# A change to a kernel

A Trainium2 kernel in raw Bass. Each change is traced through the code before it is run; then its result is given, and at the end why.

## The inputs

From the reference program:

~~~python
kernel_name = 'mk_cond_seq_d2_seqx_r4_060ba0'
~~~

The reference program's inputs, by name, type and shape:

~~~text
x: float32 [4, 512, 256]
cond_2048: float32 [4, 512]
mask_BxS_ff1: float32 [4, 512]
mask_BxS_ik0: int32 [4, 512]
L0_cond_norm_w: float32 [256]
L0_cond_norm_b: float32 [256]
L0_cond_q_w: float32 [256, 256]
L0_cond_q_b: float32 [256]
L0_cond_k_w: float32 [256, 256]
L0_cond_k_b: float32 [256]
L0_cond_v_w: float32 [256, 256]
L0_cond_v_b: float32 [256]
L0_cond_emb_w: float32 [512, 512]
L0_cond_emb_b: float32 [512]
L0_cond_sb_norm_w: float32 [256]
L0_cond_sb_norm_b: float32 [256]
L0_cond_out_w: float32 [256, 256]
L0_cond_out_b: float32 [256]
L1_cond_norm_scale: float32 [256]
L1_cond_norm_bias: float32 [256]
L1_cond_Wq: float32 [256, 256]
L1_cond_bq: float32 [256]
L1_cond_Wk: float32 [256, 256]
L1_cond_bk: float32 [256]
L1_cond_Wv: float32 [256, 256]
L1_cond_bv: float32 [256]
L1_cond_film_emb_W: float32 [512, 512]
L1_cond_film_emb_b: float32 [512]
L1_cond_film_norm_scale: float32 [256]
L1_cond_film_norm_bias: float32 [256]
L1_cond_film_out_W: float32 [256, 256]
L1_cond_film_out_b: float32 [256]
~~~

## The kernel

This version passes the check below. Parts that the changes do not touch are left out, as marked.

~~~python
import concourse.bass as bass
from concourse import mybir
from contextlib import ExitStack
F32 = mybir.dt.float32
F32R = mybir.dt.float32r
BF16 = mybir.dt.bfloat16
I32 = mybir.dt.int32
ALU = mybir.AluOpType
ACT = mybir.ActivationFunctionType
AX = mybir.AxisListType
P = 128
LN_EPS = 1e-5
MASK_PENALTY = 1e6
HIDDEN_KEY = -1e30
RSQRT_GUESS = 1597463007.0
NEWTON_STEPS = 3
ROW_MASK = 64
ROW_MAX = 96
ROWS_SCORE = 96
ROWS_SHIFTED = 98
PLACES = {
    0: [[], [("v", 0)], [("ln_next", 0)], [("v", 1), ("ye", 3)]],
# ... lines 23 to 38 left out
NEXT = ("zt", "qk", "ln_next", "z_next")
OWN = ("v", "c", "ye", "yt")
PREPARE = ("w_late", "film_rows", "film_turn", "bias_rows", "bias_turn")
NO_PRODUCT = ("w_late", "ye", "hi_a", "hi_c", "k1e", "k1n", "ln_a", "ln_b", "ln_c", "ln_next", "z_a", "z_b", "z_c", "z_next", "softmax_q")
WITH_PRODUCT = [piece for k in range(16) for place in PLACES[k] for piece in place if piece[0] not in NO_PRODUCT]
BANK = {piece: i % 2 for i, piece in enumerate(WITH_PRODUCT)}
def film_seq_kernel(nc, x, cond_2048, mask_BxS_ff1, mask_BxS_ik0,
# ... lines 46 to 49 left out
    B, T, D = x.shape
    E = cond_2048.shape[1]
    H, DH = 16, 16
    TT = T // P
    KC = D // P
    EC = E // P
    HG = 4
    G = H // HG
    PV_PLACE = 2
    M_HEAD = 32
    LEAD = 6
    assert T == 512 and D == H * DH == 256 and B == 4 and 2 * D == E
    ctx = ExitStack()
    with ctx:
        def sb(name, shape, dt=F32, scope=ctx):
            return scope.enter_context(nc.sbuf_tensor(name, shape, dt))
        def sem(name):
            return ctx.enter_context(nc.semaphore(name))
# ... lines 68 to 84 left out
        x_in = sb("x_in", [P, TT, D])
# ... lines 86 to 99 left out
        yt_sb = sb("yt_sb", [P, T])
# ... lines 101 to 108 left out
        ln = {n: dict(stats=sb(f"stats_{n}", [P, TT, 6]), sum=sb(f"sum_{n}", [P, TT, 2]),
                      diff=sb(f"diff_{n}", [P, TT]), mean=sb(f"mean_{n}", [P, TT]),
                      var=sb(f"var_{n}", [P, TT]), nhalf=sb(f"nhalf_{n}", [P, TT]), y=sb(f"rstd_{n}", [P, TT]),
                      t=sb(f"newton_{n}", [P, TT])) for n in ("next", "last")}
        s_ps, m_ps, y_ps, w_ps = [
            [ctx.enter_context(nc.psum_tensor(f"{name}_ps{i}", [P, T], F32)) for i in range(count)]
            for name, count in (("s", 2), ("m", 3), ("y", 1), ("w", 2))]
        M_COUNT = H * TT
        M_BANK = [i % 3 for i in range(M_COUNT - 1)] + [1]
        M_AGO = [next(a for a in range(1, M_COUNT) if M_BANK[i - a] == M_BANK[i]) for i in range(M_COUNT)]
        VW = DH + 1
# ... lines 120 to 127 left out
        PER = {}
        def batch_sem(name, per):
            s = sem(name)
            PER[name] = per
            return s
        def at(name, b, n):
            return PER[name] * b + n
        S = {name: batch_sem(name, per) for name, per in dict(
# ... lines 136 to 179 left out
        yk = sb("yk", [P, TT, D])
        zn = sb("zn", [P, TT, D])
        x_res = sb("x_res", [P, TT, D])
        film_u = sb("film_u", [P, T])
        at_hi = sb("at_hi", [P, KC, T], F32R)
        at_lo = sb("at_lo", [P, KC, T], F32R)
        q1 = sb("q1_sb", [P, TT, D])
        v1 = sb("v1_sb", [P, TT, D])
        k1 = sb("k1_sb", [P, KC, T])
        film_h = k1
# ... lines 190 to 192 left out
        EB = 16
        CD = 24
        MC = 40
        fcols = cols[:, FW0:FW0 + 8].rearrange("p (l w c) -> p l w c", l=2, w=2)
        def scale_col(w, c):
            n = NW0 if w in (Q0, K0, V0) else NW1
            return cols[:, n + c:n + c + 1]
        def raw(w, c):
            return wperm[:, w, c, :] if w in (Q0, K0) else wraw[:, w, c, :] if w == V0 else wraw_late[:, w - K1, c, :]
        def tiles(ap):
            return ap.rearrange("(t p) d -> p t d", p=P)
        def regroup(ap):
            return ap.rearrange("p (g h d) -> p g d h", g=G, h=HG)
        FILM_STEPS = 11
        block = ctx.enter_context(nc.Block())
        def batch_of(name, n, b, first, last):
            if name in PREPARE:
                return b if first else None
            if name in NEXT or (name == "c" and n == 0):
                return None if last else b + 1
            if name in OWN and not (name in ("ye", "yt") and n == G - 1):
                return b
            return None if first else b - 1
        def pieces(k, place, b, first, last):
            for name, n in PLACES[k][place]:
                bb = batch_of(name, n, b, first, last)
                if bb is not None:
                    yield name, n, bb
        LAST_ONLY = [(name, n) for k in range(H) for place in PLACES[k] for name, n in place
                     if name not in NEXT + OWN + PREPARE or (name in ("ye", "yt") and n == G - 1)]
        def batches(eng, step, prepared, tail):
            for k in range(H):
                step(0, k, True, False)
            prepared()
            with eng.Fori(1, B - 1) as b:
                for k in range(H):
                    step(b, k, False, False)
            for k in range(H):
                step(B - 1, k, False, True)
            tail(B - 1)
        @block.sync
        def _(sp):
            def words(ap):
                return ap.bitcast(F32)
            for i, v in enumerate((norm_w0, norm_b0, norm_w1, norm_b1)):
                sp.dma_start(nrows[KC * i:KC * i + KC, :], v.rearrange("(c p) -> c p", p=P)).then_inc(norm_in, 16)
            row = 0
            for v, n in ((film_w0, KC), (film_b0, KC), (film_w1, KC), (film_b1, KC), (emb_b0, EC), (emb_b1, EC)):
                sp.dma_start(vrows[row:row + n, :], v.rearrange("(c p) -> c p", p=P)).then_inc(vec_in, 16)
                row += n
            sp.dma_start(vrows[CD - 8:CD - 8 + B * EC, :], cond_2048.rearrange("b (k p) -> (b k) p", p=P)).then_inc(vec_in, 16)
            sp.dma_start(vrows[MC - 8:MC - 8 + B * TT, :], mask_BxS_ff1.rearrange("b (t p) -> (b t) p", p=P)).then_inc(vec_in, 16)
            sp.dma_start(hrows_i[:, :], mask_BxS_ik0.rearrange("b (t p) -> (b t) p", p=P)).then_inc(vec_in, 16)
            sp.dma_start(wraw[:, V0, :, :], v_w0.rearrange("(c p) n -> p c n", p=P)).then_inc(wv_in, 16)
            for i, w in enumerate((k_w1, q_w1, v_w1, out_w0, out_w1)):
                sp.dma_start(wraw_late[:, i, :, :], w.rearrange("(c p) n -> p c n", p=P)).then_inc(w_late_in, 16)
            for i, w in enumerate((emb_w0, emb_w1)):
                sp.dma_start(embw[:, i, :, :], w.rearrange("(c p) n -> p c n", p=P)).then_inc(emb_in, 16)
            for i, v in enumerate((out_b0, out_b1)):
                sp.dma_start(outb[:, i, :], v.rearrange("(a n) -> a n", a=1).broadcast_to([P, D])).then_inc(outb_in, 16)
            def fill_group(b, g):
                mc, part = g // 2, slice(64 * (g % 2), 64 * (g % 2) + 64)
                for stack, i, order in ((qs[g], 0, (qk_hi, qk_hi, qk_lo, qk_lo)),
                                        (ks[g], 1, (qk_hi, qk_lo, qk_hi, qk_lo))):
                    for r, src in enumerate(order):
                        sp.dma_start(words(stack[DH * r:DH * r + DH, :, :]), words(src[part, i, mc, :]))\
                          .then_inc(fill[g], 16)
                for r, src in enumerate((mrow_hi, mrow_lo)):
                    sp.dma_start(words(ks[g][ROW_MASK + r:ROW_MASK + r + 1, :, :]),
                                 words(src[:, :]).unsqueeze(1).broadcast_to([1, HG, T])).then_inc(fill[g], 16)
            def shift_rows(b, g):
                sp.wait_ge(S["c_lo"], at("c_lo", b, g + 1))
                for r, src in enumerate((crow_hi, crow_lo)):
                    dst = qs[g][ROW_MAX + r:ROW_MAX + r + 1, :, :]
                    sp.dma_start(words(dst).rearrange("a h (t p) -> a (h t) p", p=P), words(src[:, :]))\
                      .then_inc(c_in[g % 2], 16)
            def step(b, k, first, last):
                if k in (0, 5, 9, 13) and not (last and k > 0):
                    h = k + LEAD
                    sp.wait_ge(S["m_red"], at("m_red", b, TT * h + 1))
                    if first and k == 0:
                        sp.wait_ge(stack_set, 12)
                    fill_group(*{0: (b, 3), 5: (b + 1, 0), 9: (b + 1, 1), 13: (b + 1, 2)}[k])
                if k in (2, 6, 10):
                    shift_rows(b, (k + 2) // 4)
                if not last and k == 14:
                    shift_rows(b + 1, 0)
            sp.wait_ge(S["mrow_lo"], 1)
            for g in range(3):
                sp.wait_ge(stack_set, 3 * g + 3)
                sp.wait_ge(S["qk_lo"], 2 * (g // 2) + 2)
                fill_group(0, g)
            shift_rows(0, 0)
            def tail(b):
                sp.wait_ge(S["stored"], at("stored", b + 1, 16))
            batches(sp, step, lambda: None, tail)
        def newton(pool, which, name, b):
            t = ln[which]
            s, done = S[name], 0
            def after(ins):
                nonlocal done
                done += 1
                ins.then_inc(s, 1)
                pool.wait_ge(s, at(name, b, done))
            for _ in range(NEWTON_STEPS):
                after(pool.tensor_tensor(t["t"][:, :], t["y"][:, :], t["y"][:, :], ALU.mult))
                after(pool.tensor_tensor(t["t"][:, :], t["t"][:, :], t["nhalf"][:, :], ALU.mult))
                after(pool.tensor_tensor(t["t"][:, :], t["t"][:, :], three_halves[:, :], ALU.add))
                after(pool.tensor_tensor(t["y"][:, :], t["y"][:, :], t["t"][:, :], ALU.mult))
        NEWTON = 4 * NEWTON_STEPS
        STATS = TT + 8
        LN_OF = {"next": ("next", x_in, x_in), "a": ("last", y0, zn), "b": ("last", x_res, zn),
                 "c": ("last", yk, zn)}
        @block.gpsimd
        def _(pool):
# ... lines 308 to 310 left out
                               base=0, pattern=[[-1, P]], channel_multiplier=1).then_inc(ident_set, 1)
            for i, v in enumerate((q_b0, k_b0, v_b0)):
                pool.dma_start(brow[:, i, :], v.rearrange("(a n) -> a n", a=1)).then_inc(bias_in, 16)
            def piece(name, n, b):
                if name.startswith("ln_"):
                    which = name[3:]
                    pool.wait_ge(S[f"bn_{which}"], at(f"bn_{which}", b, STATS))
                    newton(pool, LN_OF[which][0], f"newton_{which}", b)
                    if which == "a":
                        pool.wait_ge(S["res_in"], at("res_in", b, 16))
                        if isinstance(b, int) and b == 0:
                            pool.wait_ge(outb_in, 32)
                        pool.tensor_tensor(x_res[:, :, :], x_res[:, :, :],
                                           outb[:, 0:1, :].broadcast_to([P, TT, D]), ALU.add)\
                            .then_inc(S["res_b"], 1)
                if name == "z_b":
                    pool.wait_ge(S["z_b"], at("z_b", b, 4))
                    pool.tensor_tensor(x_res[:, :, :], x_res[:, :, :],
                                       outb[:, 1:2, :].broadcast_to([P, TT, D]), ALU.add)\
                        .then_inc(S["res_c"], 1)
                if name in ("hi_a", "hi_c"):
                    f = "f" + name[-1]
                    pool.wait_ge(S[f + "_hi"], at(f + "_hi", b, n + 1))
                    pool.tensor_tensor(at_lo[:, n, :], film_h[:, n, :], at_hi[:, n, :].bitcast(F32),
                                       ALU.subtract).then_inc(S[f + "_lo"], 1)
            def step(b, k, first, last):
                for place in range(4):
                    for name, n, bb in pieces(k, place, b, first, last):
                        piece(name, n, bb)
            def tail(b):
                for name, n in LAST_ONLY:
                    piece(name, n, b)
            def stack_rows(g):
                for i, (rows, value) in enumerate(((qs[g][ROW_MASK:ROW_MAX, :, :], 1.0),
                                                   (ks[g][ROW_MASK:ROW_MAX, :, :], 0.0),
                                                   (ks[g][ROW_MAX:ROWS_SHIFTED, :, :], 1.0))):
                    pool.memset(rows.bitcast(F32), value).then_inc(stack_set, 1)
                    pool.wait_ge(stack_set, 3 * g + i + 1)
# ... lines 349 to 371 left out
        def _(act):
            act.dma_start(x_in[:, :, :], tiles(x[0])).then_inc(S["x_in"], 16)
            for i, w in enumerate((q_w0, k_w0)):
                act.dma_start(wraw[:, i, :, :], w.rearrange("(c p) n -> p c n", p=P)).then_inc(wqk_in, 16)
            act.dma_start(mrow[:, :], mask_BxS_ff1[0:1, :]).then_inc(S["mrow_in"], 16)
            def weight_hi(w):
                for c in range(KC):
                    if w in (O0, O1):
                        act.activation(wh[:, w, c, :], raw(w, c), ACT.Copy).then_inc(w_hi_set, 1)
                    else:
                        act.activation(wh[:, w, c, :], raw(w, c), ACT.Copy, scale=scale_col(w, c)).then_inc(w_hi_set, 1)
            act.wait_ge(cols_set, 1)
            for w in (Q0, K0):
                act.wait_ge(perm_set, w + 1)
                weight_hi(w)
            def piece(name, n, b):
                if name not in NO_PRODUCT:
                    w_now = w_ps[BANK[name, n]]
                if name == "zt":
                    if n == 0 and not (isinstance(b, int) and b == 0):
                        act.wait_ge(S["v_mm"], at("v_mm", b - 1, 2))
# ... lines 393 to 412 left out
                elif name in ("film_a", "film_c"):
                    f, layer = "f" + name[-1], 0 if name == "film_a" else 1
                    act.wait_ge(S[f + "_mm"], at(f + "_mm", b, n + 1))
                    if n == 0 and layer == 0:
                        act.wait_ge(S["film_now"], at("film_now", b, 2))
                    if n == 1:
                        act.wait_ge(S[f + "_h"], at(f + "_h", b, 1))
                    for which, func, dst in (("_u", ACT.Identity, film_u[:, :]), ("_t", ACT.Tanh, film_h[:, n, :])):
                        act.activation(dst, w_now[:, :], func, scale=film_now[:, layer, 0, n:n + 1],
                                       bias=film_now[:, layer, 1, n:n + 1]).then_inc(S[f + which], 1)
                elif name in ("hi_a", "hi_c"):
                    f = "f" + name[-1]
                    act.wait_ge(S[f + "_h"], at(f + "_h", b, n + 1))
                    act.activation(at_hi[:, n, :], film_h[:, n, :], ACT.Copy).then_inc(S[f + "_hi"], 1)
                elif name == "z1t":
                    act.wait_ge(S["z1_mm"], at("z1_mm", b, n + 1))
                    act.activation(at_hi[:, n, :], w_now[:, :], ACT.Copy).then_inc(S["z1_hi"], 1)
                elif name == "w_late":
                    act.wait_ge(w_late_in, 80)
# ... lines 432 to 457 left out
            def load_batch(b):
                if not isinstance(b, int) or b > 0:
                    act.wait_ge(S["zt_mm"], at("zt_mm", b - 1, 2))
                act.dma_start(x_in[:, :, :], tiles(x[b])).then_inc(S["x_in"], 16)
            def load_mask(b):
                if not isinstance(b, int) or b > 0:
                    act.wait_ge(fill[G - 1], 160 * b)
                act.dma_start(mrow[:, :], mask_BxS_ff1[bass.ds(b, 1), :]).then_inc(S["mrow_in"], 16)
            def load_last(b):
                act.wait_ge(S["stored"], at("stored", b, 16))
                act.dma_start(x_res[:, :, :], tiles(x[b])).then_inc(S["res_in"], 16)
                act.dma_start(hide[:, :].bitcast(I32), mask_BxS_ik0[bass.ds(b, 1), :].broadcast_to([P, T])).then_inc(S["hide_in"], 16)
            def store(b):
                act.wait_ge(S["oc_set"], at("oc_set", b, 2))
                act.dma_start(tiles(out[b]), x_res[:, :, :]).then_inc(S["stored"], 16)
            def exponentials(b, k, j):
                act.wait_ge(S["s_mm"], at("s_mm", b, HG * k + j + 1))
                if not (isinstance(b, int) and H * b + k < 2):
                    act.wait_ge(S["pv"], at("pv", b, HG * (k - 2) + j + 1))
                act.activation(probs[:, k % 2, j, :], s_ps[j % 2][:, :], ACT.Exp).then_inc(S["exp"], 1)
            def step(b, k, first, last):
                if k == 0:
                    if not last:
                        load_batch(b + 1)
                if k == 1 and not first:
                    load_last(b - 1)
                if k == 2 and not last:
                    load_mask(b + 1)
                for place in range(4):
                    exponentials(b, k, place)
                    for name, n, bb in pieces(k, place, b, first, last):
                        piece(name, n, bb)
                if k == H - 1 and not first:
                    store(b - 1)
            def tail(b):
                load_last(b)
                for name, n in LAST_ONLY:
                    piece(name, n, b)
                store(b)
            piece("zt", 0, 0)
            piece("zt", 1, 0)
# ... lines 499 to 503 left out
            act.wait_ge(cols_set, 2)
            act.activation(cond_t[:, :], cols[:, CD:CD + B * EC], ACT.Tanh, scale=0.5).then_inc(cond_set, 1)
            def prepared():
                act.wait_ge(w_lo_set, 16)
                act.wait_ge(film_set, FILM_STEPS)
                act.wait_ge(bias_set, 10)
                act.sem_inc(S["stored"], 16)
            batches(act, step, prepared, tail)
        @block.vector
        def _(dve):
            nm = nc.vector
            def statistics(which, b, wait):
                scratch, src, _ = LN_OF[which]
                t = ln[scratch]
                s, name, done = S[f"bn_{which}"], f"bn_{which}", 0
                def then(ins):
                    nonlocal done
                    done += 1
                    ins.then_inc(s, 1)
                def settled():
                    dve.wait_ge(s, at(name, b, done))
                wait()
                for i in range(TT):
                    then(dve.bn_stats(t["stats"][:, i, :], src[:, i, :]))
                settled()
                even, odd = t["stats"][:, :, 1:3], t["stats"][:, :, 4:6]
                then(dve.tensor_tensor(t["sum"][:, :, :], even, odd, ALU.add))
                then(dve.tensor_tensor(t["diff"][:, :], even[:, :, 0], odd[:, :, 0], ALU.subtract))
                settled()
                then(dve.tensor_scalar(t["mean"][:, :], t["sum"][:, :, 0], 0.5, None, ALU.mult))
                then(dve.tensor_scalar(t["var"][:, :], t["sum"][:, :, 1], 1.0 / D, LN_EPS, ALU.mult, ALU.add))
                then(dve.scalar_tensor_tensor(t["diff"][:, :], t["diff"][:, :], 0.25, t["diff"][:, :],
                                              ALU.mult, ALU.mult))
                settled()
                then(dve.tensor_tensor(t["var"][:, :], t["var"][:, :], t["diff"][:, :], ALU.add))
                settled()
                then(dve.tensor_scalar(t["nhalf"][:, :], t["var"][:, :], -0.5, None, ALU.mult))
                then(dve.tensor_scalar(t["y"][:, :].bitcast(I32), t["var"][:, :].bitcast(I32), -0.5,
                                       RSQRT_GUESS, ALU.mult, ALU.add))
            def normalise(which, b):
                scratch, src, dst = LN_OF[which]
                t = ln[scratch]
                dve.wait_ge(S[f"newton_{which}"], at(f"newton_{which}", b, NEWTON))
                for i in range(TT):
                    dve.tensor_scalar(dst[:, i, :], src[:, i, :], t["mean"][:, i:i + 1], t["y"][:, i:i + 1],
                                      ALU.subtract, ALU.mult).then_inc(S[f"z_{which}"], 1)
            dve.memset(three_halves[:, :], 1.5).then_inc(ones_set, 1)
            dve.memset(ones_row[:, :].bitcast(F32), 1.0).then_inc(ones_set, 1)
            statistics("next", 0, lambda: dve.wait_ge(S["x_in"], 16))
            dve.wait_ge(cols_mm, 1)
            dve.tensor_copy(cols[:, 0:8], y_ps[0][:, 0:8]).then_inc(cols_set, 1)
            dve.wait_ge(wqk_in, 32)
# ... lines 556 to 564 left out
            def weight_lo(w):
                dve.wait_ge(w_hi_set, 2 * w + 2)
                for c in range(KC):
                    if w in (O0, O1):
                        dve.tensor_tensor(wl[:, w, c, :], raw(w, c), wh[:, w, c, :].bitcast(F32), ALU.subtract)\
                           .then_inc(w_lo_set, 1)
                    else:
                        dve.scalar_tensor_tensor(wl[:, w, c, :], raw(w, c), scale_col(w, c),
                                                 wh[:, w, c, :].bitcast(F32), ALU.mult, ALU.subtract)\
                           .then_inc(w_lo_set, 1)
            def split_bias(dst, rows, ps, done):
                dve.tensor_tensor(rows, ps, rows, ALU.add).then_inc(bias_set, 1)
                dve.wait_ge(bias_set, done + 1)
                dve.tensor_copy(bias_hi[:, dst], rows).then_inc(bias_set, 1)
                dve.wait_ge(bias_set, done + 2)
                dve.tensor_tensor(bias_lo[:, dst], rows, bias_hi[:, dst].bitcast(F32), ALU.subtract)\
                   .then_inc(bias_set, 1)
            weight_lo(Q0)
            weight_lo(K0)
            def piece(name, n, b):
                if name not in NO_PRODUCT:
                    w_now = w_ps[BANK[name, n]]
                if name.startswith("ln_"):
                    which = name[3:]
                    ready = {"next": lambda: dve.wait_ge(S["x_in"], at("x_in", b, 16)),
                             "a": lambda: dve.wait_ge(S["y_set"], at("y_set", b, G)),
                             "b": lambda: dve.wait_ge(S["oa_set"], at("oa_set", b, 2)),
                             "c": lambda: dve.wait_ge(S["y1_set"], at("y1_set", b, 4))}[which]
                    statistics(which, b, ready)
                elif name in ("z_a", "z_b", "z_c", "z_next"):
                    normalise(name[2:], b)
                    if name == "z_a":
                        dve.tensor_copy(film_now[:, :, 0, :].unsqueeze(3), film_s[:, :, :, bass.ds(b, 1)]).then_inc(S["film_now"], 1)
# ... lines 598 to 614 left out
                elif name == "c":
# ... lines 616 to 621 left out
                    dve.tensor_tensor(crow_lo[:, :], w_now[0:HG * TT, 0:P], crow_hi[:, :].bitcast(F32),
                                      ALU.subtract).then_inc(S["c_lo"], 1)
                elif name == "yt":
                    dve.wait_ge(S["yt_mm"], at("yt_mm", b, n + 1))
# ... lines 626 to 630 left out
                    dve.tensor_tensor(dst, heads[:, :, :, 0:DH],
                                      recip[:, :].rearrange("p (t h) -> p t h", h=HG).unsqueeze(3)
                                      .broadcast_to([P, TT, HG, DH]), ALU.mult).then_inc(S["y_set"], 1)
                elif name in ("film_a", "film_c"):
                    f = "f" + name[-1]
                    dve.wait_ge(S[f + "_t"], at(f + "_t", b, n + 1))
                    dve.scalar_tensor_tensor(film_h[:, n, :], film_h[:, n, :], 1.0, film_u[:, :],
                                             ALU.add, ALU.mult).then_inc(S[f + "_h"], 1)
                elif name == "out_a":
                    dve.wait_ge(S["oa_mm"], at("oa_mm", b, n + 1))
                    dve.wait_ge(S["res_b"], at("res_b", b, 1))
                    xr = x_res[:, 2 * n:2 * n + 2, :].rearrange("p t d -> p (t d)")
                    dve.tensor_tensor(xr, w_now[:, :], xr, ALU.add).then_inc(S["oa_set"], 1)
                elif name == "z1t":
                    dve.wait_ge(S["z1_hi"], at("z1_hi", b, n + 1))
                    dve.tensor_tensor(at_lo[:, n, :], w_now[:, :], at_hi[:, n, :].bitcast(F32), ALU.subtract)\
                       .then_inc(S["z1_lo"], 1)
                elif name == "k1":
                    dve.wait_ge(S["k1_mm"], at("k1_mm", b, n + 1))
                    dve.wait_ge(S["hide_set"], at("hide_set", b, 1))
                    dve.scalar_tensor_tensor(k1[:, n, :], w_now[:, :], bias_cols[:, 4 + n:5 + n], hide[:, :],
                                             ALU.add, ALU.add).then_inc(S["k1_b"], 1)
                    dve.wait_ge(S["k1_b"], at("k1_b", b, n + 1))
                    dve.tensor_reduce(k1max[:, n:n + 1], k1[:, n, :], AX.X, ALU.max, negate=True)\
# ... lines 655 to 730 left out
            def mask_row(b):
                dve.wait_ge(S["mrow_in"], at("mrow_in", b, 16))
                dve.tensor_scalar(mrow[:, :], mrow[:, :], -1.0, MASK_PENALTY, ALU.add, ALU.mult)\
                   .then_inc(S["mrow_shift"], 1)
                dve.wait_ge(S["mrow_shift"], at("mrow_shift", b, 1))
                dve.tensor_copy(mrow_hi[:, :], mrow[:, :]).then_inc(S["mrow_hi"], 1)
                dve.wait_ge(S["mrow_hi"], at("mrow_hi", b, 1))
                dve.tensor_tensor(mrow_lo[:, :], mrow[:, :], mrow_hi[:, :].bitcast(F32), ALU.subtract)\
                   .then_inc(S["mrow_lo"], 1)
            def mask_cols(b):
                dve.wait_ge(cols_set, 3)
                if not (isinstance(b, int) and b == 0):
                    dve.wait_ge(S["v_set"], at("v_set", b - 1, 4))
                dve.tensor_copy(mcol_now[:, :], cols[:, bass.ds(b * TT + MC, TT)]).then_inc(S["mcol"], 1)
            def maximum(b, h, t):
                g, j = h // HG, h % HG
                if j == 0 and t == 0 and not (isinstance(b, int) and G * b + g < 2):
                    dve.wait_ge(S["c_mm"], at("c_mm", b, g - 1))
                dve.wait_ge(S["m_mm"], at("m_mm", b, TT * h + t + 1))
                dve.tensor_reduce(negmax[:, g % 2, TT * j + t:TT * j + t + 1], m_ps[M_BANK[TT * h + t]][:, :], AX.X,
                                  ALU.max, negate=True).then_inc(S["m_red"], 1)
            def step(b, k, first, last):
                for place in range(TT):
                    if not (last and k + LEAD >= H):
                        maximum(b + (k + LEAD) // H, (k + LEAD) % H, place)
                    before = (k, place - 1) if place > 0 else (k - 1, TT - 1)
                    if before[0] >= 0:
                        for name, n, bb in pieces(*before, b, first, last):
                            piece(name, n, bb)
            def full_step(b, k, first, last):
                if k == 0:
                    mask_cols(b)
                step(b, k, first, last)
                if k == 3 and not last:
                    mask_row(b + 1)
            def tail(b):
                for name, n in LAST_ONLY:
                    piece(name, n, b)
            dve.wait_ge(bias_mm, 1)
            dve.wait_ge(perm_set, 4)
            bp = bperm[:, :, :].rearrange("a w d -> a (w d)")
            dve.tensor_tensor(bp, m_ps[0][0:1, :], bp, ALU.add).then_inc(bias_set, 1)
            piece("zt", 0, 0)
            piece("zt", 1, 0)
            dve.wait_ge(bias_mm, 2)
            dve.tensor_copy(bias_cols[:, 0:4], m_ps[1][:, 0:4]).then_inc(bias_set, 1)
            mask_row(0)
            for n in range(4):
                piece("qk", n, 0)
            dve.wait_ge(vec_in, 16 * 9)
            dve.tensor_scalar(hrows[:, :], hrows_i[:, :], 1.0, None, ALU.is_equal).then_inc(hid_rows, 1)
            dve.wait_ge(bias_mm, 3)
            split_bias(slice(0, D), brow[:, 2, :], s_ps[0][0:1, 0:D], 2)
# ... lines 784 to 788 left out
            dve.wait_ge(cond_set, 1)
            dve.tensor_scalar(cond_h[:, :], cols[:, CD:CD + B * EC], 0.5, None, ALU.mult).then_inc(cond_set, 1)
            dve.wait_ge(cond_set, 2)
            dve.scalar_tensor_tensor(cond_s[:, :], cond_t[:, :], 1.0, cond_h[:, :], ALU.add, ALU.mult)\
# ... lines 793 to 798 left out
            def prepared():
                dve.wait_ge(bias_mm, 6)
                dve.wait_ge(film_mm, 3)
            batches(dve, full_step, prepared, tail)
        @block.tensor
        def _(pe):
            free = [None, None]
            def split_product(dst, lhs, rhs, extra=None, stop_all=True):
                terms = [(a, c, b2) for c in range(KC) for a, b2 in ((0, 0), (0, 1), (1, 0))]
                for i, (a, c, b2) in enumerate(terms):
                    ins = pe.matmul(dst, lhs[a](c), rhs[b2](c), start=(i == 0),
                                    stop=(i == len(terms) - 1 and extra is None))
                if extra is not None:
                    for i, row in enumerate((bias_hi, bias_lo)):
                        ins = pe.matmul(dst, ones_row[:, :], row[:, extra], start=False, stop=(i == 1))
                return ins
            def shift_product(dst, nb, w_of):
                for c in range(KC):
                    ins = pe.matmul(dst, cols[:, nb + c:nb + c + 1], w_of(c), start=(c == 0), stop=(c == KC - 1))
                ins.then_inc(bias_mm, 1)
            def weights(w, cols_of=slice(0, D)):
                return [lambda c: wh[:, w, c, cols_of], lambda c: wl[:, w, c, cols_of]]
            def tokens(hi, lo, t=None):
                s = slice(0, T) if t is None else slice(P * t, P * t + P)
                return [lambda c: hi[:, c, s], lambda c: lo[:, c, s]]
            def turn(dst, src, c, blocks_of):
                for t in range(TT):
                    ins = pe.transpose(dst[:, P * t:P * t + P], blocks_of(src, t, c), ident[:, :])
                return ins
            token_block = lambda src, t, c: src[:, t, P * c:P * c + P]
            feature_block = lambda src, t, c: src[:, c, P * t:P * t + P]
            def piece(name, n, b):
                if name in NO_PRODUCT:
                    return
                bank = BANK[name, n]
                w_now = w_ps[bank]
                if free[bank] is not None:
                    pe.wait_ge(*free[bank])
                def give(reader, b, n):
                    free[bank] = (S[reader], at(reader, b, n))
                if name == "zt":
                    if n == 0:
                        pe.wait_ge(S["z_next"], at("z_next", b, 4))
                    turn(w_now, x_in, n, token_block).then_inc(S["zt_mm"], 1)
                    give("zt_lo", b, n + 1)
                elif name == "qk":
# ... lines 845 to 851 left out
                elif name == "v":
# ... lines 853 to 855 left out
                    for t in (2 * n, 2 * n + 1):
                        ins = split_product(w_now[:, D * (t % 2):D * (t % 2) + D], tokens(zt_hi, zt_lo, t),
                                            weights(V0), extra=slice(0, D))
                    ins.then_inc(S["v_mm"], 1)
                    give("v_set", b, 2 * n + 2)
                elif name == "c":
                    pe.wait_ge(S["m_red"], at("m_red", b, 16 * n + 16))
                    pe.transpose(w_now[0:HG * TT, 0:P], negmax[:, n % 2, :], ident[:, :]).then_inc(S["c_mm"], 1)
                    give("c_lo", b, n + 1)
                elif name in ("film_a", "film_c"):
                    f = "f" + name[-1]
                    if n == 0:
                        z = "z_" + name[-1]
                        pe.wait_ge(S[z], at(z, b, 4))
                    turn(w_now, zn, n, token_block).then_inc(S[f + "_mm"], 1)
                    give(f + "_t", b, n + 1)
                elif name in ("out_a", "out_c"):
                    f, o, w = "f" + name[-1], "o" + name[-1], O0 if name == "out_a" else O1
                    if n == 0:
                        pe.wait_ge(S[f + "_hi"], at(f + "_hi", b, 2))
                        pe.wait_ge(S[f + "_lo"], at(f + "_lo", b, 2))
                    for t in (2 * n, 2 * n + 1):
                        ins = split_product(w_now[:, D * (t % 2):D * (t % 2) + D], tokens(at_hi, at_lo, t),
                                            weights(w))
                    ins.then_inc(S[o + "_mm"], 1)
                    give(o + "_set", b, n + 1)
                elif name == "z1t":
                    if n == 0:
                        pe.wait_ge(S["z_b"], at("z_b", b, 4))
                    turn(w_now, zn, n, token_block).then_inc(S["z1_mm"], 1)
                    give("z1_lo", b, n + 1)
                elif name == "k1":
                    if n == 0:
                        pe.wait_ge(S["z1_hi"], at("z1_hi", b, 2))
                        pe.wait_ge(S["z1_lo"], at("z1_lo", b, 2))
                    split_product(w_now[:, :], weights(K1, slice(P * n, P * n + P)),
                                  tokens(at_hi, at_lo)).then_inc(S["k1_mm"], 1)
                    give("k1_b", b, n + 1)
                elif name == "qv":
# ... lines 895 to 898 left out
                elif name == "k1t":
                    pe.wait_ge(S["k1_n"], at("k1_n", b, n + 1))
                    turn(w_now, k1, n, feature_block).then_inc(S["kt_mm"], 1)
                    give("kt_set", b, n + 1)
                elif name == "q1t":
                    pe.wait_ge(S["q1_exp"], at("q1_exp", b, 1))
                    turn(w_now, q1, n, token_block).then_inc(S["qt_mm"], 1)
                    give("qt_set", b, n + 1)
                elif name == "attn":
# ... lines 908 to 958 left out
            def maxima_scores(b, h, t):
                g, j = h // HG, h % HG
                if t == 0 and j == 0:
                    pe.wait_ge(fill[h // HG], 160 * (b + 1))
                i = TT * h + t
                if not (isinstance(b, int) and M_COUNT * b + i < M_AGO[i]):
                    pe.wait_ge(S["m_red"], at("m_red", b, i - M_AGO[i] + 1))
                pe.matmul(m_ps[M_BANK[TT * h + t]][:, :], qs[g][0:ROWS_SCORE, j, P * t:P * t + P],
                          ks[g][0:ROWS_SCORE, j, :], start=True, stop=True).then_inc(S["m_mm"], 1)
            def scores(b, k, j):
                g, c = k // TT, k % TT
                if c == 0 and j == 0:
                    pe.wait_ge(c_in[g % 2], 32 * (2 * b + g // 2 + 1))
                if not (isinstance(b, int) and 64 * b + HG * k + j < 2):
                    pe.wait_ge(S["exp"], at("exp", b, HG * k + j - 1))
                pe.matmul(s_ps[j % 2][:, :], ks[g][0:ROWS_SHIFTED, j, P * c:P * c + P],
                          qs[g][0:ROWS_SHIFTED, j, :], start=True, stop=True).then_inc(S["s_mm"], 1)
            def products(b, k):
                g, c = k // TT, k % TT
                if c == 0 and not (isinstance(b, int) and G * b + g < 1):
                    pe.wait_ge(S["y_ev"], at("y_ev", b, g))
                if g == 0:
                    pe.wait_ge(S["v_set"], at("v_set", b, c + 1))
                for j in range(HG):
                    pe.wait_ge(S["exp"], at("exp", b, HG * k + j + 1))
                    v = VW * (HG * g + j)
                    pe.matmul(y_ps[0][M_HEAD * j:M_HEAD * j + M_HEAD, :], v_aug[:, c, v:v + M_HEAD],
                              probs[:, k % 2, j, :], start=(c == 0), stop=(c == TT - 1)).then_inc(S["pv"], 1)
            def step(b, k, first, last):
                for place in range(TT):
                    if not (last and k + LEAD >= H):
                        maxima_scores(b + (k + LEAD) // H, (k + LEAD) % H, place)
                    scores(b, k, place)
                    for name, n, bb in pieces(k, place, b, first, last):
                        piece(name, n, bb)
                    if place == PV_PLACE and (k > 0 or not first):
                        products(*((b, k - 1) if k > 0 else (b - 1, H - 1)))
            def full_step(b, k, first, last):
                if k == 0:
                    free[0] = free[1] = (S["m_red"], at("m_red", b, TT * LEAD + 1))
                step(b, k, first, last)
            def tail(b):
                products(b, H - 1)
                for name, n in LAST_ONLY:
                    piece(name, n, b)
            pe.wait_ge(ident_set, 2)
            pe.wait_ge(norm_in, 16 * 4)
            pe.transpose(y_ps[0][:, 0:8], nrows[:, :], ident[0:8, 0:8]).then_inc(cols_mm, 1)
# ... lines 1007 to 1012 left out
            for i in range(2):
                for c in range(KC):
                    ins = pe.transpose(m_ps[1][:, 2 * i + c:2 * i + c + 1], bperm[0:1, i, P * c:P * c + P],
                                       ident[0:1, 0:1])
            ins.then_inc(bias_mm, 1)
            pe.wait_ge(w_lo_set, 4)
            for n in range(4):
# ... lines 1020 to 1033 left out
            def prepared():
                pe.wait_ge(w_lo_set, 16)
                pe.wait_ge(film_set, FILM_STEPS)
                pe.wait_ge(bias_set, 10)
            batches(pe, full_step, prepared, tail)
_NAMES = ['x', 'cond_2048', 'mask_BxS_ff1', 'mask_BxS_ik0'] + [
# ... lines 1040 to 1043 left out
def kernel(**inputs):
# ... lines 1045 to 1050 left out
    for name in _NAMES:
        a = _np.ascontiguousarray(inputs[name])
        arrays[f"in_{name}"] = a
        args.append(nc.dram_tensor(f"in_{name}", a.shape, _mybir.dt.from_np(a.dtype), kind="ExternalInput").ap())
    result = nc.dram_tensor("out_0", inputs['x'].shape, _mybir.dt.float32, kind="ExternalOutput").ap()
# ... lines 1056 to 1059 left out
~~~

## The check

Each version is built for the chip and then run in the instruction-level simulator with its race detector on. The run must end, and the outputs must be finite and agree with the reference within bounds. A version can fail by a data race, a semaphore race, a deadlock, NaN or inf, wrong values, a read of memory that it has not written, or a refusal by the build. The simulator fills memory that was never written with NaN and refuses most reads of bytes that still belong to an earlier tile.

## Change 1, to the kernel above

~~~diff
--- before.py
+++ after.py
@@ -113,6 +113,8 @@
         s_ps, m_ps, y_ps, w_ps = [
             [ctx.enter_context(nc.psum_tensor(f"{name}_ps{i}", [P, T], F32)) for i in range(count)]
             for name, count in (("s", 2), ("m", 3), ("y", 1), ("w", 2))]
+        TAIL_BANKS = [(w_ps[0], None), (w_ps[1], None)] + [(bank, "m_red") for bank in m_ps] + [
+            (bank, "exp") for bank in s_ps]
         M_COUNT = H * TT
         M_BANK = [i % 3 for i in range(M_COUNT - 1)] + [1]
         M_AGO = [next(a for a in range(1, M_COUNT) if M_BANK[i - a] == M_BANK[i]) for i in range(M_COUNT)]
@@ -180,7 +182,7 @@
         yk = sb("yk", [P, TT, D])
         zn = sb("zn", [P, TT, D])
         x_res = sb("x_res", [P, TT, D])
-        film_u = sb("film_u", [P, T])
+        film_u = (sb("film_u", [P, T]), yt_sb)
         at_hi = sb("at_hi", [P, KC, T], F32R)
         at_lo = sb("at_lo", [P, KC, T], F32R)
         q1 = sb("q1_sb", [P, TT, D])
@@ -220,6 +222,14 @@
                     yield name, n, bb
         LAST_ONLY = [(name, n) for k in range(H) for place in PLACES[k] for name, n in place
                      if name not in NEXT + OWN + PREPARE or (name in ("ye", "yt") and n == G - 1)]
+        TAIL_TURN = {}
+        for piece_of_tail in LAST_ONLY:
+            if piece_of_tail[0] not in NO_PRODUCT:
+                TAIL_TURN[piece_of_tail] = (len(TAIL_TURN) + 1) % len(TAIL_BANKS)
+        def bank_of(name, n, in_tail):
+            if name in NO_PRODUCT:
+                return None
+            return TAIL_BANKS[TAIL_TURN[name, n]][0] if in_tail else w_ps[BANK[name, n]]
         def batches(eng, step, prepared, tail):
             for k in range(H):
                 step(0, k, True, False)
@@ -286,6 +296,19 @@
             def tail(b):
                 sp.wait_ge(S["stored"], at("stored", b + 1, 16))
             batches(sp, step, lambda: None, tail)
+        def newton_fused(dve, which, name, b):
+            t = ln[which]
+            s, done = S[name], 0
+            def after(ins, count=1):
+                nonlocal done
+                done += count
+                ins.then_inc(s, count)
+                dve.wait_ge(s, at(name, b, done))
+            for _ in range(NEWTON_STEPS):
+                after(dve.tensor_tensor(t["t"][:, :], t["y"][:, :], t["y"][:, :], ALU.mult))
+                after(dve.tensor_tensor(t["t"][:, :], t["t"][:, :], t["nhalf"][:, :], ALU.mult))
+                after(dve.scalar_tensor_tensor(t["y"][:, :], t["t"][:, :], 1.5, t["y"][:, :],
+                                               ALU.add, ALU.mult), 2)
         def newton(pool, which, name, b):
             t = ln[which]
             s, done = S[name], 0
@@ -311,11 +334,12 @@
                                base=0, pattern=[[-1, P]], channel_multiplier=1).then_inc(ident_set, 1)
             for i, v in enumerate((q_b0, k_b0, v_b0)):
                 pool.dma_start(brow[:, i, :], v.rearrange("(a n) -> a n", a=1)).then_inc(bias_in, 16)
-            def piece(name, n, b):
+            def piece(name, n, b, in_tail=False):
                 if name.startswith("ln_"):
                     which = name[3:]
                     pool.wait_ge(S[f"bn_{which}"], at(f"bn_{which}", b, STATS))
-                    newton(pool, LN_OF[which][0], f"newton_{which}", b)
+                    if not in_tail:
+                        newton(pool, LN_OF[which][0], f"newton_{which}", b)
                     if which == "a":
                         pool.wait_ge(S["res_in"], at("res_in", b, 16))
                         if isinstance(b, int) and b == 0:
@@ -328,7 +352,7 @@
                     pool.tensor_tensor(x_res[:, :, :], x_res[:, :, :],
                                        outb[:, 1:2, :].broadcast_to([P, TT, D]), ALU.add)\
                         .then_inc(S["res_c"], 1)
-                if name in ("hi_a", "hi_c"):
+                if name in ("hi_a", "hi_c") and not in_tail:
                     f = "f" + name[-1]
                     pool.wait_ge(S[f + "_hi"], at(f + "_hi", b, n + 1))
                     pool.tensor_tensor(at_lo[:, n, :], film_h[:, n, :], at_hi[:, n, :].bitcast(F32),
@@ -339,7 +363,7 @@
                         piece(name, n, bb)
             def tail(b):
                 for name, n in LAST_ONLY:
-                    piece(name, n, b)
+                    piece(name, n, b, True)
             def stack_rows(g):
                 for i, (rows, value) in enumerate(((qs[g][ROW_MASK:ROW_MAX, :, :], 1.0),
                                                    (ks[g][ROW_MASK:ROW_MAX, :, :], 0.0),
@@ -384,9 +408,8 @@
             for w in (Q0, K0):
                 act.wait_ge(perm_set, w + 1)
                 weight_hi(w)
-            def piece(name, n, b):
-                if name not in NO_PRODUCT:
-                    w_now = w_ps[BANK[name, n]]
+            def piece(name, n, b, in_tail=False):
+                w_now = bank_of(name, n, in_tail)
                 if name == "zt":
                     if n == 0 and not (isinstance(b, int) and b == 0):
                         act.wait_ge(S["v_mm"], at("v_mm", b - 1, 2))
@@ -415,9 +438,7 @@
                     act.wait_ge(S[f + "_mm"], at(f + "_mm", b, n + 1))
                     if n == 0 and layer == 0:
                         act.wait_ge(S["film_now"], at("film_now", b, 2))
-                    if n == 1:
-                        act.wait_ge(S[f + "_h"], at(f + "_h", b, 1))
-                    for which, func, dst in (("_u", ACT.Identity, film_u[:, :]), ("_t", ACT.Tanh, film_h[:, n, :])):
+                    for which, func, dst in (("_u", ACT.Identity, film_u[n][:, :]), ("_t", ACT.Tanh, film_h[:, n, :])):
                         act.activation(dst, w_now[:, :], func, scale=film_now[:, layer, 0, n:n + 1],
                                        bias=film_now[:, layer, 1, n:n + 1]).then_inc(S[f + which], 1)
                 elif name in ("hi_a", "hi_c"):
@@ -490,9 +511,10 @@
                 if k == H - 1 and not first:
                     store(b - 1)
             def tail(b):
-                load_last(b)
                 for name, n in LAST_ONLY:
-                    piece(name, n, b)
+                    piece(name, n, b, True)
+                    if name == "ye":
+                        load_last(b)
                 store(b)
             piece("zt", 0, 0)
             piece("zt", 1, 0)
@@ -522,8 +544,8 @@
                     ins.then_inc(s, 1)
                 def settled():
                     dve.wait_ge(s, at(name, b, done))
-                wait()
                 for i in range(TT):
+                    wait(i)
                     then(dve.bn_stats(t["stats"][:, i, :], src[:, i, :]))
                 settled()
                 even, odd = t["stats"][:, :, 1:3], t["stats"][:, :, 4:6]
@@ -549,7 +571,7 @@
                                       ALU.subtract, ALU.mult).then_inc(S[f"z_{which}"], 1)
             dve.memset(three_halves[:, :], 1.5).then_inc(ones_set, 1)
             dve.memset(ones_row[:, :].bitcast(F32), 1.0).then_inc(ones_set, 1)
-            statistics("next", 0, lambda: dve.wait_ge(S["x_in"], 16))
+            statistics("next", 0, lambda i: dve.wait_ge(S["x_in"], 16))
             dve.wait_ge(cols_mm, 1)
             dve.tensor_copy(cols[:, 0:8], y_ps[0][:, 0:8]).then_inc(cols_set, 1)
             dve.wait_ge(wqk_in, 32)
@@ -581,16 +603,18 @@
                    .then_inc(bias_set, 1)
             weight_lo(Q0)
             weight_lo(K0)
-            def piece(name, n, b):
-                if name not in NO_PRODUCT:
-                    w_now = w_ps[BANK[name, n]]
+            def piece(name, n, b, in_tail=False):
+                w_now = bank_of(name, n, in_tail)
                 if name.startswith("ln_"):
                     which = name[3:]
-                    ready = {"next": lambda: dve.wait_ge(S["x_in"], at("x_in", b, 16)),
-                             "a": lambda: dve.wait_ge(S["y_set"], at("y_set", b, G)),
-                             "b": lambda: dve.wait_ge(S["oa_set"], at("oa_set", b, 2)),
-                             "c": lambda: dve.wait_ge(S["y1_set"], at("y1_set", b, 4))}[which]
+                    ready = {"next": lambda i: dve.wait_ge(S["x_in"], at("x_in", b, 16)),
+                             "a": lambda i: dve.wait_ge(S["y_set"], at("y_set", b, G)),
+                             "b": lambda i: dve.wait_ge(S["oa_set"], at("oa_set", b, i // 2 + 1)),
+                             "c": lambda i: dve.wait_ge(S["y1_set"], at("y1_set", b, i + 1))}[which]
                     statistics(which, b, ready)
+                    if in_tail:
+                        dve.wait_ge(S[f"bn_{which}"], at(f"bn_{which}", b, STATS))
+                        newton_fused(dve, LN_OF[which][0], f"newton_{which}", b)
                 elif name in ("z_a", "z_b", "z_c", "z_next"):
                     normalise(name[2:], b)
                     if name == "z_a":
@@ -634,8 +658,13 @@
                 elif name in ("film_a", "film_c"):
                     f = "f" + name[-1]
                     dve.wait_ge(S[f + "_t"], at(f + "_t", b, n + 1))
-                    dve.scalar_tensor_tensor(film_h[:, n, :], film_h[:, n, :], 1.0, film_u[:, :],
+                    dve.scalar_tensor_tensor(film_h[:, n, :], film_h[:, n, :], 1.0, film_u[n][:, :],
                                              ALU.add, ALU.mult).then_inc(S[f + "_h"], 1)
+                elif name in ("hi_a", "hi_c") and in_tail:
+                    f = "f" + name[-1]
+                    dve.wait_ge(S[f + "_hi"], at(f + "_hi", b, n + 1))
+                    dve.tensor_tensor(at_lo[:, n, :], film_h[:, n, :], at_hi[:, n, :].bitcast(F32),
+                                      ALU.subtract).then_inc(S[f + "_lo"], 1)
                 elif name == "out_a":
                     dve.wait_ge(S["oa_mm"], at("oa_mm", b, n + 1))
                     dve.wait_ge(S["res_b"], at("res_b", b, 1))
@@ -765,7 +794,7 @@
                     mask_row(b + 1)
             def tail(b):
                 for name, n in LAST_ONLY:
-                    piece(name, n, b)
+                    piece(name, n, b, True)
             dve.wait_ge(bias_mm, 1)
             dve.wait_ge(perm_set, 4)
             bp = bperm[:, :, :].rearrange("a w d -> a (w d)")
@@ -802,7 +831,7 @@
             batches(dve, full_step, prepared, tail)
         @block.tensor
         def _(pe):
-            free = [None, None]
+            free = [None] * len(TAIL_BANKS)
             def split_product(dst, lhs, rhs, extra=None, stop_all=True):
                 terms = [(a, c, b2) for c in range(KC) for a, b2 in ((0, 0), (0, 1), (1, 0))]
                 for i, (a, c, b2) in enumerate(terms):
@@ -821,17 +850,19 @@
             def tokens(hi, lo, t=None):
                 s = slice(0, T) if t is None else slice(P * t, P * t + P)
                 return [lambda c: hi[:, c, s], lambda c: lo[:, c, s]]
-            def turn(dst, src, c, blocks_of):
+            def turn(dst, src, c, blocks_of, arrived=None):
                 for t in range(TT):
+                    if arrived is not None:
+                        pe.wait_ge(*arrived(t))
                     ins = pe.transpose(dst[:, P * t:P * t + P], blocks_of(src, t, c), ident[:, :])
                 return ins
             token_block = lambda src, t, c: src[:, t, P * c:P * c + P]
             feature_block = lambda src, t, c: src[:, c, P * t:P * t + P]
-            def piece(name, n, b):
+            def piece(name, n, b, in_tail=False):
                 if name in NO_PRODUCT:
                     return
-                bank = BANK[name, n]
-                w_now = w_ps[bank]
+                bank = TAIL_TURN[name, n] if in_tail else BANK[name, n]
+                w_now = bank_of(name, n, in_tail)
                 if free[bank] is not None:
                     pe.wait_ge(*free[bank])
                 def give(reader, b, n):
@@ -864,10 +895,9 @@
                     give("c_lo", b, n + 1)
                 elif name in ("film_a", "film_c"):
                     f = "f" + name[-1]
-                    if n == 0:
-                        z = "z_" + name[-1]
-                        pe.wait_ge(S[z], at(z, b, 4))
-                    turn(w_now, zn, n, token_block).then_inc(S[f + "_mm"], 1)
+                    z = "z_" + name[-1]
+                    turn(w_now, zn, n, token_block, (lambda t: (S[z], at(z, b, t + 1))) if n == 0 else None)\
+                        .then_inc(S[f + "_mm"], 1)
                     give(f + "_t", b, n + 1)
                 elif name in ("out_a", "out_c"):
                     f, o, w = "f" + name[-1], "o" + name[-1], O0 if name == "out_a" else O1
@@ -880,9 +910,8 @@
                     ins.then_inc(S[o + "_mm"], 1)
                     give(o + "_set", b, n + 1)
                 elif name == "z1t":
-                    if n == 0:
-                        pe.wait_ge(S["z_b"], at("z_b", b, 4))
-                    turn(w_now, zn, n, token_block).then_inc(S["z1_mm"], 1)
+                    turn(w_now, zn, n, token_block, (lambda t: (S["z_b"], at("z_b", b, t + 1))) if n == 0 else None)\
+                        .then_inc(S["z1_mm"], 1)
                     give("z1_lo", b, n + 1)
                 elif name == "k1":
                     if n == 0:
@@ -999,8 +1028,11 @@
                 step(b, k, first, last)
             def tail(b):
                 products(b, H - 1)
+                for i, (_, reader) in enumerate(TAIL_BANKS):
+                    if reader is not None:
+                        free[i] = (S[reader], at(reader, b, H * TT))
                 for name, n in LAST_ONLY:
-                    piece(name, n, b)
+                    piece(name, n, b, True)
             pe.wait_ge(ident_set, 2)
             pe.wait_ge(norm_in, 16 * 4)
             pe.transpose(y_ps[0][:, 0:8], nrows[:, :], ident[0:8, 0:8]).then_inc(cols_mm, 1)
~~~

### Trace

**Step 1. Hunks in order.**
- `TAIL_BANKS` lists 7 PSUM banks: 2 of `w_ps`, 3 of `m_ps` (reader `m_red`), 2 of `s_ps` (reader `exp`).
- `film_u` becomes the pair (film_u, `yt_sb`).
- `TAIL_TURN` and `bank_of` choose a bank per product piece in the tail.
- `newton_fused` is three instructions per Newton step, the last adding 2 to the semaphore.
- Pool: in the tail it skips `newton` and the `at_lo` subtraction.
- ACT: it uses `bank_of`; film writes `film_u[n]` and loses the `f_h` wait at n == 1; the tail issues `load_last` after `ye`.
- DVE: `wait(i)` per tile; tail Newton and tail `hi_a`/`hi_c` run here.
- PE: `free` has 7 entries; transposes wait per tile; the tail seeds `free[2..6]`.

**Step 2. Names and types.** `yt_sb = sb("yt_sb", [P, T])` is fp32, 128 × 512, declared before `film_u`, the same shape as the old buffer. `bank_of` gives None for `NO_PRODUCT` names, where the old code bound no `w_now` at all. Prologue calls such as `piece("zt", 0, 0)` default to `in_tail=False` and keep `w_ps[BANK[...]]`. Nothing is undefined in the printed lines.

**Step 3. Newton counts.** `NEWTON` is 4·3 = 12. The fused form adds 1 + 1 + 2 per step, also 12. Arithmetic: t = y², t = t·nhalf, y = (t + 1.5)·y, equal to the four-instruction form. Does each same-engine read see its source? The Trainium skill's Vector page says the DRAIN does not make a same-engine read-after-write safe; `dve.wait_ge(s, at(name, b, done))` follows every instruction. Before the first one, `STATS` = 4 + 8 = 12, and `then` runs 4 + 2 + 3 + 1 + 2 = 12 times, so the added `bn_` wait covers `y` and `nhalf`.

**Step 4. Two engines raise `newton_a`.** Pool raises it in batches 0 to 2, DVE in batch 3. Can a pool increment meet a DVE wait? DVE's `normalise` for batch 2 waited for 12·2 + 12 = 36, pool's last value. DVE starts from 36, and its waits run 37, 38, 40 up to 48. Pool waits on none of these in the tail. One writer per interval.

**Step 5. `at_lo` on DVE in the tail.** DVE's `film_a` n raises `fa_h`; ACT's `hi_a` n waits for n + 1 and raises `fa_hi`; DVE's `hi_a` n waits for that and raises `fa_lo`. All follow one `LAST_ONLY` order, and each of these waits points to an earlier piece or, within `hi_a` n, from DVE to ACT, so no cycle forms. PE's wait for `fa_lo` of batch 2 precedes, on PE, the transposes that begin batch 3's chain, so the new increments cannot meet it. The operands are SBUF tensors starting at partition 0, which is legal on DVE.

**Step 6. Tail banks.** `LAST_ONLY` starts with `ye` 3 (no product). The first product piece takes turn 1, `w_ps[1]`, then turns 2 to 6, then 0. Indices 0 and 1 mean the same banks as in `BANK`, so the `free` values left by k = 15 remain right. For `m_ps`, `at("m_red", 3, 64)` demands the last of the 64 reductions; for `s_ps`, the last of the 64 `exp` activations. Could PE write while ACT or DVE still reads one? Those waits are on the reading instructions' own increments, so no collision remains. Wrapping after 7 waits on the last `give` of that bank. Every printed transpose or product group rewrites its bank region with start or overwrite semantics.

**Step 7. Waits lost with two-bank cycling.** The old cycling held PE back two pieces; did that protect SBUF? `zn`: `z_b` depends on `ln_b`, which waits `oa_set`, behind `out_a`, behind both `film_a` transposes. `at_hi`: `z1t` writes come after `z_b`, hence after the `out_a` products. `film_h` = `k1`: `k1` waits a product that PE issued after waiting `fa_lo` at 2, so the subtraction's reads are over. `film_c` writes `k1` only after `fc_mm`, raised after the `k1t` transposes; the tensor engine page has matmuls completing in program order. The `qv`, `attn` and `y1` bodies are left out.

**Step 8. `yt_sb` as the second film buffer.** This is live in the main loop also. Does ACT's write at n == 1 destroy head outputs that PE has not transposed? It waits `fa_mm` (or `fc_mm`) at 2, and PE completes in order, so any `yt` transposes issued earlier are done. It would fail only if a film piece stood between a `ye` n and its `yt` n; the printed `PLACES` entry has `ye` 3 at k = 0 place 3, and the rest is left out. In the tail, `yt` 3 feeds `ln_a`, so the order is fixed there.

**Step 9. The opposite hazard.** A later `ye` overwriting `yt_sb` before DVE's film read: DVE raises `f_h`, and ACT's `hi_a` n = 1 waits `f_h` at 2. If `ye` is ACT's and follows that piece it is ordered. `ye`'s body is not printed. The removed wait at n == 1 guarded only the shared buffer; `film_u[0]` is next written by another film layer, after `hi_*` has waited `f_h`.

**Step 10. Per-tile waits.** `out_a` n writes tiles 2n and 2n + 1, so `i // 2 + 1` gives 1, 1, 2, 2. `normalise` raises `z_` once per tile, so `t + 1` matches; n = 1 inherits all four from n = 0. `y1_set` at `i + 1` presumes the i-th increment is tile i of `yk`; four increments and four tiles fit, but the writer is left out.

**Step 11. `load_last` after `ye`.** k = 0 holds `v` 0, `ln_next`, then `v` 1 and `ye` 3, so `ye` 3 is the only tail `ye` and ACT's first tail piece. The load is issued once, before any piece needing `res_in` or `hide_in`. It still waits `stored` for batch 2, whose store was issued at k = 15. No cycle results.

**Step 12. Weighing.** No printed line leads to a failure. The riskiest new access is `yt_sb` written by film n = 1 beside the next batch's heads. `fa_mm` closes it on the PE side and `hi_a`'s `f_h` wait on the reading side, subject to the unprinted placement. Second is the `y1_set` tile order. If either breaks, a data race would be met first. The forecast is a pass.

Verdict before the run: it passes the check (chance of passing: 77 in 100).

### Result

The version passed the check.

## Why change 1 passed

A near version failed with a data race:

~~~text
RaceCondition: Single-core race (core 0)
READ(rstd_last) without proper synchronization with prior op WRITE(rstd_last) which is DVE instruction #740, but this READ is only synchronized with DVE instructions through #738.
Prior Instruction I-3072 : DVE TensorScalarPtr out=[dt.int32@rstd_last_set:[[4, 128], [1, 4]]] in=[dt.int32@var_last_set:[[4, 128], [1, 4]], -0.5, 1597463007] op0=AluOpType.mult reverse0=False op1=AluOpType.add reverse1=False apply_transpose=False is_tensor_scalar_addr=False is_scalar_tensor_tensor=False is_tensor_tensor_scan=False negate_second_output=False  update:S[bn_a]++1
[cut]
~~~

From that version to this one:

~~~diff
--- before.py
+++ after.py
@@ -614,4 +614,5 @@
                     statistics(which, b, ready)
                     if in_tail:
+                        dve.wait_ge(S[f"bn_{which}"], at(f"bn_{which}", b, STATS))
                         newton_fused(dve, LN_OF[which][0], f"newton_{which}", b)
                 elif name in ("z_a", "z_b", "z_c", "z_next"):
~~~

The easiest place to break is the hand-over from `statistics` to `newton_fused`, which the tail now runs on one engine. `statistics` makes 4 + 2 + 3 + 1 + 2 = 12 increments, but its last `settled()` stands after the tenth. The writes of `t["nhalf"]` and `t["y"]`, the eleventh and twelfth, have no wait behind them inside that function.

The first Newton instruction reads `t["y"]` twice. In this version `dve.wait_ge(S[f"bn_{which}"], at(f"bn_{which}", b, STATS))` stands between, and `STATS = TT + 8` is 12, so both writes are complete.

The near version differs only by lacking that line. Its message names the write of `rstd_last`, DVE #740, updating `bn_a`, and says the read is synchronized only through #738. That fits the code: the last settled write is the `t["var"]` add, then `nhalf`, then `y`. The reader is not printed; likely it is the first `tensor_tensor` of `newton_fused`.

The rule comes from the message and agrees with the Trainium skill's Vector page: program order and the DRAIN do not make a same-engine read-after-write safe. In the kernel before the change, `newton` ran on `pool` behind `pool.wait_ge(S[f"bn_{which}"], at(f"bn_{which}", b, STATS))`, and DVE read the result only after `newton_a` reached its count.

The trace in hindsight. The forecast was right. Step 3 decided it: it counted 12 increments and saw that the added `bn_` wait covers `y` and `nhalf`; `y` is the write that the near version's message names. Steps 7 to 11 leaned in part on bodies left out: `ye`, most of `PLACES`, the writer of `y1_set`, and `qv` and `attn`. Step 4's 36 and 48 also assume 12 increments per batch for `newton_a`, a table that is not printed. The pass settles in the simulator the two doubts left in step 12, `yt_sb` beside the heads and the tile order behind `y1_set`; it says nothing of the chip.

To carry over. When work moves from another engine onto the engine that produces its inputs, check that the consumer-side semaphore wait moves with it, and count whether the producer's last internal wait covers its final writes.
